# A change to a kernel

A Trainium2 kernel in raw Bass. Each change is traced through the code before it is run; then its result is given, and at the end why.

## The inputs

From the reference program:

~~~python
kernel_name = 'mk_xattn_seq_d1_seqx_r4_1eb0af'
~~~

The reference program's inputs, by name, type and shape:

~~~text
x: float32 [16, 128, 320]
ctx_768: float32 [16, 128, 192]
L0_xattn_Wq: float32 [320, 320]
L0_xattn_Wk: float32 [192, 320]
L0_xattn_Wv: float32 [192, 320]
L0_xattn_Wq_ca: float32 [4, 320]
L0_xattn_Wk_ca: float32 [192, 320]
L0_xattn_Wv_ca: float32 [192, 320]
L0_xattn_Wout: float32 [320, 320]
L0_xattn_b_out: float32 [320]
~~~

## The kernel

This version passes the check below. Parts that the changes do not touch are left out, as marked.

~~~python
from contextlib import ExitStack
import concourse.bass as bass
from concourse import mybir
F32 = mybir.dt.float32
F32R = mybir.dt.float32r
BF16 = mybir.dt.bfloat16
U32 = mybir.dt.uint32
ACT = mybir.ActivationFunctionType
ALU = mybir.AluOpType
AX = mybir.AxisListType
B, S, HID = 16, 128, 320
CAD, T = 192, 4
HEADS = 8
D = HID // HEADS
SCALE = float(D) ** -0.5
KEYS = S - T
PAIRS = B // 2
KC = 3 * D
NC = 3
# ... lines 20 to 26 stand in the diff
M_PART = [0, 0, 0, 1, 1, 2]
CA_PART = [0, 1, 2, 0, 1, 0]
class At:
    def __init__(self, j, a, b, kind):
        self.j, self.a, self.b, self.kind = j, a, b, kind
        self.par = b % 2
    def lin(self, per, off=0):
        if self.a == 0:
            return per * self.b + off
        return self.j * (per * self.a) + (per * self.b + off)
    def half(self, per, off=0):
# ... lines 38 to 42 left out
class Ring:
    def __init__(self, prologue, first, mid, last, epilogue):
        self.lists = dict(prologue=prologue, first=first, mid=mid, last=last, epilogue=epilogue)
    def no(self, at, name):
        n = {k: len(v) for k, v in self.lists.items()}
        if at == "prologue":
            k = self.lists["prologue"].index(name)
            return k, k % 2
        if at == "epilogue":
            k = n["prologue"] + n["first"] + (PAIRS - 2) * n["mid"] + n["last"]
            k += self.lists["epilogue"].index(name)
            return k, k % 2
        k = self.lists[at.kind].index(name)
        if at.kind == "first":
            k += n["prologue"]
# ... lines 58 to 65 stand in the diff
            + late * LATE_A[2] + front * ["QT01"] + late * LATE_A[3] + front * ["V0", "V1"])
def of_d(late, end, front):
    return (front * ["ctxT"] + late * LATE_D[0] + ["PV0"] + end * ["out0"]
# ... lines 69 to 79 stand in the diff
        def sb(name, shape, dt=F32):
            return stack.enter_context(nc.sbuf_tensor(name, shape, dt))
        def ps(name, dt=F32):
            return stack.enter_context(nc.psum_tensor(name, [128, 512], dt))
        def sem(name):
            return stack.enter_context(nc.semaphore(name))
        wq = sb("wq", [KC, NC, QW])
        wk = sb("wk", [CC, 2, QW])
        wv = sb("wv", [CC, 2, HID])
        wk_ca = sb("wk_ca", [CC, 2, PAD])
        wv_ca = sb("wv_ca", [CC, 2, PAD])
        wout = sb("wout", [KC, NC, HID])
        wq_ca = sb("wq_ca", [T, PAD])
        wq_r = [sb(f"wq_r{i}", [KC, NC, QW], F32R) for i in range(2)]
        wk_r = [sb(f"wk_r{i}", [CC, 2, QW], F32R) for i in range(2)]
        wv_r = [sb(f"wv_r{i}", [CC, 2, HID], F32R) for i in range(2)]
        wout_r = [sb(f"wout_r{i}", [KC, NC, HID], F32R) for i in range(2)]
        bias = sb("bias", [128, HID])
# ... lines 98 to 104 stand in the diff
        caT = sb("caT", [CC, 2, B * T])
        caQ = sb("caQ", [S, B * T])
# ... lines 107 to 113 stand in the diff
        v2_blocks = sb("v2_blocks", [KC, NC, B, HT])
        g = sb("g", [KC, NC, B, HT])
        vw = sb("vw", [128, B // 4, HID])
        x_sb = sb("x_sb", [S, 2, 2, PAD])
        ctx_sb = sb("ctx_sb", [S, 2, 2, CAD])
        xb = sb("xb", [S, 2, 2, HID])
        xT = sb("xT", [KC, NC, 2 * S])
        ctxT = sb("ctxT", [CC, 2, 2 * S])
        xT_r = [sb(f"xT_r{i}", [KC, NC, 2 * S], F32R) for i in range(2)]
        ctxT_r = [sb(f"ctxT_r{i}", [CC, 2, 2 * S], F32R) for i in range(2)]
# ... lines 124 to 127 left out
        m_rest = sb("m_rest", [S, 2 * HT])
        m_parts = sb("m_parts", [S, 2, 2 * HT], BF16)
        m_stack = sb("m_stack", [S, 2, HEADS, 32], BF16)
        m_rows = sb("m_rows", [128, 2, 2, S], BF16)
        neg_max = sb("neg_max", [S, HEADS])
        probs = sb("probs", [S, HEADS, S])
        sums = sb("sums", [S, 2, HEADS])
        recip = sb("recip", [S, 2, HEADS])
        probsT = sb("probsT", [S, HEADS, S])
        hs = sb("hs", [S, 4, PAD])
# ... lines 138 to 144 left out
        probs3 = sb("probs3", [S, 2, 2, 4, HT])
        probs3T = sb("probs3T", [128, 2, S])
        out_sb = sb("out_sb", [S, 2, HID])
        scores = [ps("scores0"), ps("scores1")]
# ... lines 149 to 151 left out
        loaded_wqca = sem("loaded_wqca")
        loaded_ca = sem("loaded_ca")
        loaded_wq = sem("loaded_wq")
        loaded_wca = sem("loaded_wca")
        loaded_wout = sem("loaded_wout")
        loaded_wkv = sem("loaded_wkv")
        loaded_bias = sem("loaded_bias")
        loaded_x = [sem("loaded_x0"), sem("loaded_x1")]
        loaded_ctx = [sem("loaded_ctx0"), sem("loaded_ctx1")]
# ... lines 161 to 177 stand in the diff
        d_drained = sem("d_drained")
        scored = sem("scored")
        maxed = sem("maxed")
        exped = sem("exped")
        turned_full = sem("turned_full")
        turned_out = sem("turned_out")
        inverted = sem("inverted")
        max3_made = sem("max3_made")
        exp3_made = sem("exp3_made")
        sum3_made = sem("sum3_made")
        inv3_made = sem("inv3_made")
        probs3_made = sem("probs3_made")
        def g_out(engine, scaled, src, r):
            for c in range(NC):
                heads = 3 if c < 2 else 2
                last = scaled(g[:, r, :, 3 * T * c:3 * T * c + heads * T],
# ... lines 194 to 205 stand in the diff
            with engine.Fori(0, (PAIRS - 2) // 2) as j:
                body(At(j, 2, 1, "mid"))
                body(At(j, 2, 2, "mid"))
            body(At(0, 0, PAIRS - 1, "last"))
        def unit(at, k):
# ... lines 211 to 233 stand in the diff
            def fixed(value):
                return value if isinstance(value, int) else sp.snap(value)
            def body(at):
# ... lines 237 to 240 left out
                if loads:
                    ahead = fixed(at.lin(2, 4))
                    x_used = fixed(RING_D.no(at, "PV1")[0] + 1)
                if at.kind != "first":
                    for b in range(2):
                        sp.wait_ge(d_drained, out_made[b])
# ... lines 247 to 253 stand in the diff
                body(At(j, 2, 2, "mid"))
            body(At(0, 0, PAIRS - 3, "mid"))
            body(At(0, 0, PAIRS - 2, "mid"))
            body(At(0, 0, PAIRS - 1, "last"))
            for b in range(2):
                sp.wait_ge(d_drained, RING_D.no("epilogue", f"out{b}")[0] + 1)
                store(b, B - 2 + b)
            for b in range(2):
                sp.wait_ge(out_free[b], 16 * (PAIRS + 1))
        @block.gpsimd
# ... lines 264 to 277 stand in the diff
                             pattern=[[KC, NC], [-D, HEADS], [0, T]], channel_multiplier=1) \
                .then_inc(made, 1)
            pool.wait_ge(made, 4)
            gp.affine_select(out=hmask[:], in_=hmask[:], compare_op=ALU.is_ge, fill=0.0, base=D - 1,
# ... lines 282 to 301 stand in the diff
                gp.tensor_tensor(rest[:, :], src, parts[:, 0, :], ALU.subtract).then_inc(done, 1)
                pool.wait_ge(done, base + 2)
                gp.tensor_tensor(parts[:, 1, :], rest[:, :], zeros[:, 0:2 * HT], ALU.add) \
                    .then_inc(done, 1)
                pool.wait_ge(done, base + 3)
            def split_r(src, parts, base, done):
                rows, n = src.shape[0], src.shape[1]
                gp.tensor_tensor(parts[0], src, zeros[0:rows, 0:n], ALU.add).then_inc(done, 1)
# ... lines 310 to 330 stand in the diff
                    src = (m_rest[:, :] if part == 2 else m_parts[:, part, :]) \
                        .rearrange("k (bh t) -> k bh t", t=T)
                    if part == 2:
                        less = m_parts[:, 1, :].rearrange("k (bh t) -> k bh t", t=T)
                        gp.tensor_tensor(dst, src, less, ALU.subtract).then_inc(m_step, 1)
                    else:
                        gp.tensor_copy(dst, src).then_inc(m_step, 1)
            def add_bias(par):
# ... lines 339 to 349 stand in the diff
                split_front(at)
                if at.kind != "first":
                    pool.wait_ge(d_drained, RING_D.no(at, "out1")[0] + 1)
                pool.wait_ge(loaded_x[1 - at.par], at.next().half(16, 16))
# ... lines 354 to 357 left out
        def _(act):
            def copy(dst, src, scale=1.0):
                return nc.scalar.activation(dst, src, ACT.Copy, scale=scale)
            def piece(at, name):
# ... lines 362 to 388 stand in the diff
                    if name[:3] == "WqT":
                        c = int(name[3])
                        rows = KC if c < 2 else HID - 2 * KC
                        ins = copy(wqT[0:rows, c, :], src[0:rows, 0:PAD])
                    elif name == "k2T":
                        for j in range(3):
                            ins = nc.scalar.activation(
                                k2_blocks[:, :, :, T * j:T * j + T],
                                src[0:KC, 0:NC * B * T].rearrange("p (c b t) -> p c b t", c=NC, b=B),
# ... lines 398 to 411 stand in the diff
                if name == "xT01":
                    ins = copy(xT[:, 0:2, :], src[0:KC, :].rearrange("p (c n) -> p c n", c=2))
                elif name == "xT2":
# ... lines 415 to 421 stand in the diff
                elif name == "QM":
                    ins = copy(qT[0:KL, par, 2, :], src[0:KL, 0:2 * S], SCALE)
                else:
                    ins = copy(v_sb[0:KEYS, par, int(name[1]), :], src[0:KEYS, 0:HID])
                ins.then_inc(a_drained, 1)
            def turn_out(at, name, dst):
                src = piece(at, name)
                copy(dst, src[0:KC, 0:NC * S].rearrange("p (c n) -> p c n", c=NC)) \
                    .then_inc(a_drained, 1)
            def exps(n, par, keys):
                for half in range(2):
                    act.wait_ge(maxed, n * 2 + (half + 1))
                    for h in range(4 * half, 4 * half + 4):
                        k = h % 4
                        last = nc.scalar.activation(
# ... lines 437 to 452 stand in the diff
                    .then_inc(a_drained, 1)
                turn_out(at, "hsT0", hsT[:, 0])
            def body(at):
# ... lines 456 to 467 left out
                exps(unit(at, 2), 0, KEYS)
                if more:
                    front(at, "QM")
# ... lines 471 to 479 stand in the diff
                act.wait_ge(d_drained, RING_D.no(at, "sc3")[0] + 1)
                nc.scalar.activation(exp3[:], less3[:], ACT.Exp).then_inc(exp3_made, 1)
                if first:
# ... lines 483 to 490 left out
        def _(dve):
            v = nc.vector
            def copy(dst, src):
                return v.tensor_copy(dst, src)
            def piece(at, name):
                n, bank = RING_D.no(at, name)
                dve.wait_ge(d_filled, n + 1)
                return bank_d[bank]
            dve.wait_ge(loaded_ca, 16)
            v.tensor_copy(ca_sel[:, :].rearrange("r (n two) -> r n two", two=2),
                          ca_all[:, :].rearrange("r (n three) -> r n three", three=3)[:, :, 0:2]) \
# ... lines 502 to 528 stand in the diff
                            .broadcast_to([S, B, 4, T])
                            for t in (ca_parts[:, 0, :], ca_parts[:, 1, :], ca_rest[:, :])]
                    if part == 2:
                        v.tensor_tensor(dst, wide[2], wide[1], ALU.subtract).then_inc(ca_split, 1)
                    else:
                        v.tensor_copy(dst, wide[part]).then_inc(ca_split, 1)
            def late(at, step):
                for name in LATE_D[step]:
# ... lines 537 to 542 left out
                    elif name == "v2T":
                        for c in range(NC):
                            ins = v.tensor_tensor(
# ... lines 546 to 549 left out
                                hmask[:, c].unsqueeze(1).broadcast_to([KC, B, HEADS, T]), ALU.mult)
                    elif name[0] == "G":
                        ins = g_out(dve, lambda o, i, s: v.tensor_scalar(o, i, s, None, ALU.mult),
                                    src, int(name[1]))
# ... lines 554 to 561 stand in the diff
                if name == "ctxT":
                    ins = copy(ctxT[:, :, :], src[0:CC, :].rearrange("p (c n) -> p c n", c=2))
                elif name == "KT01":
                    for j in range(3):
                        for c in range(2):
                            ins = v.tensor_scalar(
                                k_blocks[:, par, c, j],
                                src[0:KC, c * 2 * KEYS:(c + 1) * 2 * KEYS]
                                    .rearrange("p (b k) -> p b k", b=2),
                                hmask[:, 0, j, 0:1], None, ALU.mult)
                elif name == "KT2":
                    for j in range(2):
# ... lines 574 to 581 stand in the diff
                ins.then_inc(d_drained, 1)
            def maxima(n, keys):
                for half in range(2):
                    dve.wait_ge(scored, n * 2 + (half + 1))
# ... lines 586 to 588 left out
            def turned_copy(n, keys):
                for half in range(2):
                    dve.wait_ge(turned_full, n * 2 + (half + 1))
# ... lines 592 to 594 left out
            def norm(at, k):
# ... lines 596 to 600 left out
                v.tensor_tensor(hs[:, k, 0:HID].rearrange("q (h d) -> q h d", h=HEADS),
                                src[:, 0:HID].rearrange("q (h d) -> q h d", h=HEADS),
                                recip[:, k % 2, :].unsqueeze(2).broadcast_to([S, HEADS, D]),
                                ALU.mult).then_inc(d_drained, 1)
            def split_hidden(at, b):
                base = 4 * (PAIRS - 1) if at == "epilogue" else at.lin(4, -4)
                dve.wait_ge(a_drained, RING_A.no(at, f"hsT{b}")[0] + 1)
                copy(hsT_r[0][:, b], hsT[:, b]).then_inc(hs_split, 1)
                dve.wait_ge(hs_split, base + (2 * b + 1))
                v.tensor_tensor(hsT_r[1][:, b], hsT[:, b], hsT_r[0][:, b], ALU.subtract) \
                    .then_inc(hs_split, 1)
            def finish(at, b, par):
                src = piece(at, f"out{b}")
                if at == "epilogue":
                    dve.wait_ge(xb_made, B)
                    dve.wait_ge(out_free[b], 16 * PAIRS)
                else:
                    dve.wait_ge(xb_made, at.lin(2))
# ... lines 619 to 637 stand in the diff
                maxima(unit(at, 1), S)
                if more:
                    front(at, "ctxT")
# ... lines 641 to 696 left out
        def _(pe):
            mm = nc.tensor.matmul
            def fill_a(at, name):
                n, bank = RING_A.no(at, name)
                if not (isinstance(n, int) and n < 2):
                    pe.wait_ge(a_drained, n - 1)
                return bank_a[bank]
            def fill_d(at, name):
                n, bank = RING_D.no(at, name)
                if not (isinstance(n, int) and n < 2):
                    pe.wait_ge(d_drained, n - 1)
                return bank_d[bank]
            def got_a(at, name):
                pe.wait_ge(a_drained, RING_A.no(at, name)[0] + 1)
            def got_d(at, name):
                pe.wait_ge(d_drained, RING_D.no(at, name)[0] + 1)
            def turn(dst, src, rows, eye=None):
                return nc.tensor.transpose(dst, src, (ident if eye is None else eye)[0:rows, 0:rows])
# ... lines 715 to 719 left out
            def late(at, step):
                for name in sorted(LATE_A[step] + LATE_D[step], key=LATE_ORDER.index):
                    a = name in LATE_A[step]
                    dst = (fill_a if a else fill_d)(at, name)
                    if name == "caT":
                        for c in range(2):
                            last = turn(dst[0:CC, c * B * T:(c + 1) * B * T],
# ... lines 727 to 735 stand in the diff
                        w = wk_ca if name == "k2T" else wv_ca
                        for c in range(NC):
                            for r in range(2):
                                last = mm(dst[0:KC, c * B * T:(c + 1) * B * T],
# ... lines 740 to 751 left out
                    elif name[:2] == "VW":
                        pe.wait_ge(loaded_wout, 32)
                        got_d(at, "v2T")
                        n = int(name[2])
                        for c in range(NC):
# ... lines 757 to 764 stand in the diff
                    last = turn(dst.bitcast(BF16)[:, b * S:(b + 1) * S],
                                ca_stack[:, 8 * n + b].rearrange("q j n -> q (j n)"), S, ident16)
                return last
            def front(at, name):
                par = 0 if at == "prologue" else 1 - at.par
# ... lines 770 to 773 left out
                if name in ("xT01", "xT2"):
                    if name == "xT01":
                        pe.wait_ge(loaded_x[par], seen)
# ... lines 777 to 780 left out
                elif name == "ctxT":
                    pe.wait_ge(loaded_ctx[par], seen)
# ... lines 783 to 800 left out
                elif name in ("KT01", "KT2"):
                    if name == "KT2":
                        pe.wait_ge(ctx_split, split(2))
# ... lines 804 to 817 left out
                else:
                    pe.wait_ge(m_step, split(9))
                    dst = dst.bitcast(BF16)
                    for b in range(2):
                        for k in range(2):
                            last = turn(dst[:, (2 * b + k) * S:(2 * b + k + 1) * S],
                                        m_stack[:, b, 4 * k:4 * k + 4, :]
# ... lines 825 to 836 stand in the diff
                for half, runs in enumerate((((0, 0, 3), (1, 0, 1)), ((1, 1, 2), (2, 0, 2)))):
                    col = 0
                    for c, j, heads in runs:
                        width, rows = heads * KEYS, KL if c == 2 else KC
# ... lines 841 to 845 left out
            def turn_probs(n, keys):
                for half in range(2):
                    pe.wait_ge(exped, n * 2 + (half + 1))
# ... lines 849 to 861 left out
            def turn_hidden(at, name, k, after):
                dst = fill_a(at, name)
                pe.wait_ge(d_drained, after + 1)
                for c in range(NC):
                    last = turn(dst[0:KC, c * S:(c + 1) * S], hs[:, k, c * KC:(c + 1) * KC], S)
                last.then_inc(a_filled, 1)
            def turn_probs3(at, par):
                dst = fill_a(at, "P3T")
                pe.wait_ge(probs3_made, 2 * PAIRS if at == "epilogue" else at.lin(2))
# ... lines 871 to 873 left out
                last.then_inc(a_filled, 1)
            def project(at, b, group):
# ... lines 876 to 880 left out
                base = 4 * (PAIRS - 1) if at == "epilogue" else at.lin(4, -4)
                pe.wait_ge(hs_split, base + (2 * b + 2))
                for c in range(NC):
                    last = three(dst[:, 0:HID], lambda k: hsT_r[k][:, b, c, :],
# ... lines 885 to 920 stand in the diff
                turn_probs(unit(at, 0), S)
                channel_scores(unit(at, 1), at, 1)
                if more:
                    front(at, "ctxT")
                if not first:
                    prev = RING_D.no(at, of_d(0, 1, more)[0])[0] - 1
                    turn_probs3(at, 1 - at.par)
                    turn_hidden(at, "hsT0", 2, prev)
# ... lines 929 to 935 stand in the diff
                    turn_hidden(at, "hsT1", 3, prev)
                    if more:
                        front(at, "xT01")
                    project(at, 0, group)
                    if more:
                        front(at, "xT2")
                turn_probs(unit(at, 1), S)
# ... lines 943 to 949 stand in the diff
                    project(at, 1, group)
                weigh(at, 1)
                if more:
# ... lines 953 to 1008 left out
~~~

## The check

Each version is built for the chip and then run in the instruction-level simulator with its race detector on. The run must end, and the outputs must be finite and agree with the reference within bounds. A version can fail by a data race, a semaphore race, a deadlock, NaN or inf, wrong values, a read of memory that it has not written, or a refusal by the build. The simulator fills memory that was never written with NaN and refuses most reads of bytes that still belong to an earlier tile.

## Change 1, to the kernel above

~~~diff
--- before.py
+++ after.py
@@ -20,7 +20,7 @@
 PAD = KC * NC
 CC = CAD // 2
 HT = HEADS * T
-QC = 6 * D
+QC = 2 * KC
 QW = HID + HT
 Q_CHUNKS = [slice(0, KC), slice(KC, QC), slice(QC, QW)]
 KL = QW - QC
@@ -58,8 +58,8 @@
             return k, k % 2
         k += n["prologue"] + n["first"] - n["mid"]
         return at.lin(n["mid"], k), (n["mid"] * at.b + k) % 2
-LATE_A = [["k2T", "WqT0", "WqT2"], ["G1"], ["VW0"], ["VW2", "CA1"]]
-LATE_D = [["caT", "v2T", "WqT1"], ["G0", "G2"], ["VW1"], ["VW3"]]
+LATE_A = [["WqT0", "WqT2"], ["k2T"], ["G1", "VW0"], ["VW2"]]
+LATE_D = [["caT", "WqT1"], ["v2T"], ["G0", "G2"], ["VW1", "VW3"]]
 def of_a(late, end, front):
     return (end * ["P3T", "hsT0", "hsT1"] + front * ["xT01", "xT2"] + late * LATE_A[0]
             + late * LATE_A[1] + front * ["QM", "MT"] + ["hs1T0", "hs1T1"]
@@ -69,11 +69,11 @@
             + late * LATE_D[1] + front * ["KT2"] + end * ["out1"] + ["PV1"]
             + front * ["KT01"] + late * LATE_D[2] + front * ["MsT"] + ["PV2"]
             + late * LATE_D[3] + ["sc3", "PV3"])
-LATE_ORDER = ["caT", "k2T", "v2T", "WqT0", "WqT1", "WqT2", "G0", "G1", "G2",
-              "VW0", "VW1", "VW2", "VW3", "CA1"]
-RING_A = Ring(["caQ", "WcaT", "xT01", "xT2", "QM", "MT", "QT01", "V0", "V1"],
+LATE_ORDER = ["caT", "WqT0", "WqT1", "WqT2", "k2T", "v2T", "G0", "G1", "G2",
+              "VW0", "VW1", "VW2", "VW3"]
+RING_A = Ring(["xT01", "xT2", "WcaT", "caQ", "QM", "MT", "QT01", "V0", "V1"],
               of_a(1, 0, 1), of_a(0, 1, 1), of_a(0, 1, 0), ["P3T", "hsT0", "hsT1"])
-RING_D = Ring(["ctxT", "KT2", "KT01", "CA0", "MsT"],
+RING_D = Ring(["ctxT", "CA0", "CA1", "MsT", "KT2", "KT01"],
               of_d(1, 0, 1), of_d(0, 1, 1), of_d(0, 1, 0), ["out0", "out1"])
 def attention(nc, x, ctx, Wq, Wk, Wv, Wq_ca, Wk_ca, Wv_ca, Wout, b_out, out):
     with ExitStack() as stack:
@@ -98,7 +98,6 @@
         ident = sb("ident", [128, 128])
         ident16 = sb("ident16", [128, 128], BF16)
         zeros = sb("zeros", [128, 2 * 2 * S])
-        last_mask = sb("last_mask", [KL, 2])
         hmask = sb("hmask", [KC, NC, HEADS, T])
         ca_all = sb("ca_all", [B * T, CAD])
         ca_sel = sb("ca_sel", [B * T, S])
@@ -107,7 +106,8 @@
         ca_rest = sb("ca_rest", [S, B * T])
         ca_parts = sb("ca_parts", [S, 2, B * T], BF16)
         ca_stack = sb("ca_stack", [S, B, 4, 32], BF16)
-        ca_rows = sb("ca_rows", [128, B, 4, S], BF16)
+        ca_rows = sb("ca_rows", [128, B, S], BF16)
+        ca_now = sb("ca_now", [128, 2, 2, 4, S], BF16)
         wca_t = sb("wca_t", [KC, NC, T])
         wqT = sb("wqT", [KC, NC, PAD])
         k2_blocks = sb("k2_blocks", [KC, NC, B, 3 * T])
@@ -161,17 +161,17 @@
         out_free = [sem("out_free0"), sem("out_free1")]
         zeroed = sem("zeroed")
         made = sem("made")
-        ca_zeroed = sem("ca_zeroed")
         ca_split = sem("ca_split")
-        w_high = sem("w_high")
-        w_low = sem("w_low")
+        w_parts = sem("w_parts")
+        wq_high = sem("wq_high")
+        wq_low = sem("wq_low")
         ctx_split = sem("ctx_split")
         x_split = sem("x_split")
         hs_split = sem("hs_split")
         m_step = sem("m_step")
         xb_made = sem("xb_made")
         ca_picked = sem("ca_picked")
-        wca_copied = sem("wca_copied")
+        wca_step = sem("wca_step")
         a_filled = sem("a_filled")
         a_drained = sem("a_drained")
         d_filled = sem("d_filled")
@@ -194,12 +194,6 @@
                               src[0:KC, c * B * 3 * T:c * B * 3 * T + B * heads * T]
                                   .rearrange("p (b n) -> p b n", b=B), SCALE)
             return last
-        def ca_rows_out(copy, src, n):
-            for j in range(4):
-                last = copy(ca_rows[32 * j:32 * j + 32, 8 * n:8 * n + 8, j, :],
-                            src[32 * j:32 * j + 32, :].bitcast(BF16)
-                                .rearrange("p (b q) -> p b q", b=8))
-            return last
         block = stack.enter_context(nc.Block())
         def pairs(engine, body):
             body(At(0, 0, 0, "first"))
@@ -211,23 +205,28 @@
             return at.lin(4, k)
         @block.sync
         def _(sp):
-            def load_pair(row, par):
+            def load_x(row, par):
                 sp.dma_start(x_sb[:, par, :, 0:HID], x[bass.ds(row, 2)].rearrange("b s h -> s b h")) \
                     .then_inc(loaded_x[par], 16)
+            def load_ctx(row, par):
                 sp.dma_start(ctx_sb[:, par, :, :], ctx[bass.ds(row, 2)].rearrange("b s h -> s b h")) \
                     .then_inc(loaded_ctx[par], 16)
             def store(b, row):
                 sp.dma_start(out[bass.ds(row, 1)].rearrange("b s h -> (b s) h"), out_sb[:, b, :]) \
                     .then_inc(out_free[b], 16)
-            load_pair(0, 0)
+            load_x(0, 0)
             sp.dma_start(ca_all[:, 0:CAD], ctx[:, KEYS:S, :]).then_inc(loaded_ca, 16)
-            sp.dma_start(wq_ca[:, 0:HID], Wq_ca).then_inc(loaded_wqca, 16)
+            load_ctx(0, 0)
+            sp.dma_start(wk[:, :, 0:HID], Wk.rearrange("(c p) n -> p c n", p=CC)) \
+                .then_inc(loaded_wkv, 16)
+            sp.dma_start(wv[:, :, :], Wv.rearrange("(c p) n -> p c n", p=CC)).then_inc(loaded_wkv, 16)
             sp.dma_start(bias[:, :], b_out.partition_broadcast(128)).then_inc(loaded_bias, 16)
             for w2, w2_sb in ((Wk_ca, wk_ca), (Wv_ca, wv_ca)):
                 sp.dma_start(w2_sb[:, :, 0:HID], w2.rearrange("(c p) n -> p c n", p=CC)) \
                     .then_inc(loaded_wca, 16)
-            load_pair(2, 1)
-            sp.wait_ge(zeroed, 2)
+            load_x(2, 1)
+            load_ctx(2, 1)
+            sp.wait_ge(zeroed, 4)
             sp.dma_start(wout[:, 0:2, :], Wout[0:2 * KC, :].rearrange("(c p) n -> p c n", p=KC)) \
                 .then_inc(loaded_wout, 16)
             sp.dma_start(wout[0:HID - 2 * KC, 2, :], Wout[2 * KC:HID, :]).then_inc(loaded_wout, 16)
@@ -247,7 +246,8 @@
                         store(b, before[b])
                 if loads:
                     sp.wait_ge(d_filled, x_used)
-                    load_pair(ahead, at.par)
+                    load_x(ahead, at.par)
+                    load_ctx(ahead, at.par)
             body(At(0, 0, 0, "first"))
             with sp.Fori(0, (PAIRS - 2) // 2 - 1) as j:
                 body(At(j, 2, 1, "mid"))
@@ -264,14 +264,13 @@
         def _(pool):
             gp = nc.gpsimd
             gp.memset(wq[:, 2, :], 0.0).then_inc(zeroed, 1)
-            gp.memset(wout[:, 2, :], 0.0).then_inc(zeroed, 1)
-            gp.memset(wk[:, :, QC:QC + HT], 0.0).then_inc(zeroed, 1)
+            gp.memset(x_sb[:, :, :, HID:PAD], 0.0).then_inc(zeroed, 1)
             gp.memset(wq_ca[:, HID:PAD], 0.0).then_inc(zeroed, 1)
-            gp.memset(x_sb[:, :, :, HID:PAD], 0.0).then_inc(zeroed, 1)
             gp.memset(ident[:], 0.0).then_inc(made, 1)
             pool.wait_ge(made, 1)
             gp.affine_select(out=ident[:], in_=ident[:], compare_op=ALU.not_equal, fill=1.0, base=0,
                              pattern=[[-1, 128]], channel_multiplier=1).then_inc(made, 1)
+            gp.memset(wout[:, 2, :], 0.0).then_inc(zeroed, 1)
             gp.memset(hmask[:], 1.0).then_inc(made, 1)
             pool.wait_ge(made, 3)
             gp.affine_select(out=hmask[:], in_=hmask[:], compare_op=ALU.is_ge, fill=0.0, base=0,
@@ -282,20 +281,9 @@
                              pattern=[[-KC, NC], [D, HEADS], [0, T]], channel_multiplier=-1) \
                 .then_inc(made, 1)
             gp.memset(zeros[:], 0.0).then_inc(made, 1)
-            gp.memset(last_mask[:], 1.0).then_inc(made, 1)
-            pool.wait_ge(made, 7)
-            gp.affine_select(out=last_mask[:], in_=last_mask[:], compare_op=ALU.is_ge, fill=0.0,
-                             base=-HT, pattern=[[-D, 2]], channel_multiplier=1).then_inc(made, 1)
-            pool.wait_ge(made, 8)
-            gp.affine_select(out=last_mask[:], in_=last_mask[:], compare_op=ALU.is_ge, fill=0.0,
-                             base=HT + D - 1, pattern=[[D, 2]], channel_multiplier=-1) \
-                .then_inc(made, 1)
             gp.memset(m_stack[:, :, :, T * len(M_PART):], 0.0).then_inc(made, 1)
             gp.tensor_copy(ident16[:], ident[:]).then_inc(made, 1)
-            for b in range(2):
-                gp.memset(out_sb[:, b, 0:2], 0.0).then_inc(out_free[b], 16)
-            for t in (hs[:, :, HID:PAD], wk_ca[:, :, HID:PAD], wv_ca[:, :, HID:PAD], probs3[:]):
-                gp.memset(t, 0.0).then_inc(made, 1)
+            gp.memset(wk[:, :, HID:QW], 0.0).then_inc(made, 1)
             def split(src, rest, parts, base, done):
                 gp.tensor_tensor(parts[:, 0, :], src, zeros[:, 0:2 * HT], ALU.add).then_inc(done, 1)
                 pool.wait_ge(done, base + 1)
@@ -310,21 +298,17 @@
                 pool.wait_ge(done, base + 1)
                 gp.tensor_tensor(parts[1], src, parts[0], ALU.subtract).then_inc(done, 1)
             def split_front(at):
-                n = (lambda per: 0) if at == "prologue" else (lambda per: at.lin(per, per))
                 pool.wait_ge(d_drained, RING_D.no(at, "ctxT")[0] + 1)
                 split_r(ctxT[:].rearrange("p c n -> p (c n)"),
-                        [t[:].rearrange("p c n -> p (c n)") for t in ctxT_r], n(2), ctx_split)
+                        [t[:].rearrange("p c n -> p (c n)") for t in ctxT_r], at.lin(2, 2), ctx_split)
                 for i, (piece, c) in enumerate((("xT01", slice(0, 2)), ("xT2", slice(2, 3)))):
                     pool.wait_ge(a_drained, RING_A.no(at, piece)[0] + 1)
                     split_r(xT[:, c].rearrange("p c n -> p (c n)"),
                             [t[:, c].rearrange("p c n -> p (c n)") for t in xT_r],
-                            n(4) + 2 * i, x_split)
+                            at.lin(4, 4) + 2 * i, x_split)
             def stack_m(at):
-                if at == "prologue":
-                    base, filled = 0, RING_A.no(at, "MT")[0]
-                else:
-                    base, filled = at.lin(9, 9), RING_A.no(at, "MT")[0]
-                pool.wait_ge(a_drained, filled + 1)
+                base = at.lin(9, 9)
+                pool.wait_ge(a_drained, RING_A.no(at, "MT")[0] + 1)
                 split(m[:, :], m_rest, m_parts, base, m_step)
                 for slot, part in sorted(enumerate(M_PART), key=lambda sp: -sp[1]):
                     dst = m_stack[:, :, :, T * slot:T * slot + T].rearrange("k b h t -> k (b h) t")
@@ -339,11 +323,27 @@
                 for b in range(2):
                     gp.tensor_tensor(xb[:, par, b, :], x_sb[:, par, b, 0:HID], bias[:, :],
                                      ALU.add).then_inc(xb_made, 1)
-            split_front("prologue")
+            def split_weight(w, parts, n):
+                for c in range(w.shape[1]):
+                    cols = w.shape[2]
+                    ins = gp.tensor_tensor(parts[0][:, c], w[:, c], zeros[0:w.shape[0], 0:cols],
+                                           ALU.add)
+                ins.then_inc(w_parts, 1)
+                pool.wait_ge(w_parts, 2 * n + 1)
+                gp.tensor_tensor(parts[1][:], w[:], parts[0][:], ALU.subtract).then_inc(w_parts, 1)
+            pool.wait_ge(loaded_wkv, 32)
+            pool.wait_ge(made, 9)
+            split_weight(wk, wk_r, 0)
+            split_weight(wv, wv_r, 1)
+            for b in range(2):
+                gp.memset(out_sb[:, b, 0:2], 0.0).then_inc(out_free[b], 16)
+            for t in (hs[:, :, HID:PAD], wk_ca[:, :, HID:PAD], wv_ca[:, :, HID:PAD], probs3[:]):
+                gp.memset(t, 0.0).then_inc(made, 1)
+            pool.wait_ge(loaded_wout, 32)
+            split_weight(wout, wout_r, 2)
             pool.wait_ge(loaded_bias, 16)
             pool.wait_ge(loaded_x[0], 16)
             add_bias(0)
-            stack_m("prologue")
             def body(at):
                 if at.kind == "last":
                     return
@@ -362,27 +362,24 @@
                 n, bank = RING_A.no(at, name)
                 act.wait_ge(a_filled, n + 1)
                 return bank_a[bank]
-            def high(dst, src, n):
-                copy(dst[0][:], src[:]).then_inc(w_high, 1)
-            act.wait_ge(zeroed, 3)
-            act.dma_start(wq[:, 0:2, 0:QC], Wq[0:2 * KC, 0:QC].rearrange("(c p) n -> p c n", p=KC)) \
+            act.wait_ge(zeroed, 1)
+            act.dma_start(wq[:, 0:2, 0:HID], Wq[0:2 * KC, :].rearrange("(c p) n -> p c n", p=KC)) \
                 .then_inc(loaded_wq, 16)
-            act.dma_start(wq[:, 0:2, QC + HT:QW],
-                          Wq[0:2 * KC, QC:HID].rearrange("(c p) n -> p c n", p=KC)) \
-                .then_inc(loaded_wq, 16)
-            act.dma_start(wq[0:HID - 2 * KC, 2, 0:QC], Wq[2 * KC:HID, 0:QC]).then_inc(loaded_wq, 16)
-            act.dma_start(wq[0:HID - 2 * KC, 2, QC + HT:QW], Wq[2 * KC:HID, QC:HID]) \
-                .then_inc(loaded_wq, 16)
-            act.dma_start(wk[:, :, 0:QC], Wk[:, 0:QC].rearrange("(c p) n -> p c n", p=CC)) \
-                .then_inc(loaded_wkv, 16)
-            act.dma_start(wk[:, :, QC + HT:QW], Wk[:, QC:HID].rearrange("(c p) n -> p c n", p=CC)) \
-                .then_inc(loaded_wkv, 16)
-            act.dma_start(wv[:, :, :], Wv.rearrange("(c p) n -> p c n", p=CC)).then_inc(loaded_wkv, 16)
-            src = piece("prologue", "caQ")
-            copy(caQ[:, :], src[:, 0:B * T]).then_inc(a_drained, 1)
+            act.dma_start(wq[0:HID - 2 * KC, 2, 0:HID], Wq[2 * KC:HID, :]).then_inc(loaded_wq, 16)
+            act.dma_start(wq_ca[:, 0:HID], Wq_ca).then_inc(loaded_wqca, 16)
+            def split_x(piece_name, chunks, n):
+                src = piece("prologue", piece_name)[0:KC, 0:n * 2 * S].rearrange("p (c n) -> p c n", c=n)
+                copy(xT_r[0][:, chunks, :], src).then_inc(x_split, 1)
+                copy(xT[:, chunks, :], src).then_inc(a_drained, 1)
+            split_x("xT01", slice(0, 2), 2)
+            split_x("xT2", slice(2, 3), 1)
             src = piece("prologue", "WcaT")
             copy(wca_t[:, :, :], src[0:KC, 0:NC * T].rearrange("p (c t) -> p c t", c=NC)) \
                 .then_inc(a_drained, 1)
+            src = piece("prologue", "caQ")
+            copy(caQ[:, :], src[:, 0:B * T]).then_inc(a_drained, 1)
+            act.wait_ge(loaded_wq, 32)
+            copy(wq_r[0][:, :, 0:HID], wq[:, :, 0:HID]).then_inc(wq_high, 1)
             def late(at, step):
                 for name in LATE_A[step]:
                     src = piece(at, name)
@@ -398,14 +395,9 @@
                                 ACT.Copy, scale=hmask[:, 0, j, 0:1])
                     elif name == "G1":
                         ins = g_out(act, copy, src, 1)
-                    elif name == "CA1":
-                        ins = ca_rows_out(copy, src, 1)
                     else:
                         ins = copy(vw[:, int(name[2]), :], src[:, 0:HID])
                     ins.then_inc(a_drained, 1)
-                if step == 0:
-                    act.wait_ge(loaded_wout, 32)
-                    high(wout_r, wout, 3)
             def front(at, name):
                 par = 0 if at == "prologue" else 1 - at.par
                 src = piece(at, name)
@@ -415,7 +407,7 @@
                     ins = copy(xT[:, 2, :], src[0:KC, 0:2 * S])
                 elif name == "MT":
                     ins = copy(m[:, :].rearrange("k (b n) -> k b n", b=2),
-                               src[:, 0:2 * KL].rearrange("k (b n) -> k b n", b=2)[:, :, 0:HT])
+                               src[:, 0:2 * KL].rearrange("k (b n) -> k b n", b=2)[:, :, HID - QC:KL])
                 elif name == "QT01":
                     ins = copy(qT[:, par, 0:2, :], src[0:KC, :].rearrange("p (c n) -> p c n", c=2),
                                SCALE)
@@ -437,16 +429,11 @@
                             probs[:, h, 0:keys], scores[half][:, k * keys:(k + 1) * keys], ACT.Exp,
                             bias=neg_max[:, h:h + 1], accum_out=sums[:, par, h:h + 1])
                     last.then_inc(exped, 1)
-            front("prologue", "xT01")
-            front("prologue", "xT2")
-            act.wait_ge(loaded_wkv, 48)
-            high(wk_r, wk, 0)
-            act.wait_ge(wca_copied, 1)
-            high(wq_r, wq, 1)
-            high(wv_r, wv, 2)
-            for name in ("QM", "MT", "QT01", "V0", "V1"):
+            front("prologue", "QM")
+            front("prologue", "MT")
+            exps(0, 0, S)
+            for name in ("QT01", "V0", "V1"):
                 front("prologue", name)
-            exps(0, 0, S)
             def end_work(at):
                 src = piece(at, "P3T")
                 copy(probs3T[:, :, :], src[:, 0:2 * S].rearrange("p (b n) -> p b n", b=2)) \
@@ -471,9 +458,9 @@
                     front(at, "MT")
                 turn_out(at, "hs1T0", hs1T[:, 0])
                 turn_out(at, "hs1T1", hs1T[:, 1])
-                exps(unit(at, 3), 1, KEYS)
                 if first:
                     late(at, 2)
+                exps(unit(at, 3), 1, KEYS)
                 if more:
                     front(at, "QT01")
                     exps(unit(at, 4), 0, S)
@@ -502,27 +489,18 @@
                 .then_inc(ca_picked, 1)
             dve.wait_ge(ca_picked, 1)
             v.tensor_copy(ca_sel[:, S - 1:S], ca_all[:, CAD - 1:CAD]).then_inc(ca_picked, 1)
-            v.memset(ca_rows[:].bitcast(U32), 0).then_inc(ca_zeroed, 1)
-            v.memset(ca_stack[:, :, :, T * len(CA_PART):], 0.0).then_inc(ca_zeroed, 1)
-            dve.wait_ge(made, 5)
-            dve.wait_ge(loaded_wq, 64)
-            dve.wait_ge(a_drained, RING_A.no("prologue", "WcaT")[0] + 1)
-            v.tensor_tensor(wq[:, :, QC:QC + HT].rearrange("p c (h t) -> p c h t", h=HEADS),
-                            wca_t[:].unsqueeze(2).broadcast_to([KC, NC, HEADS, T]),
-                            hmask[:], ALU.mult).then_inc(wca_copied, 1)
-            def low(dst, src, n):
-                dve.wait_ge(w_high, n + 1)
-                v.tensor_tensor(dst[1][:], src[:], dst[0][:], ALU.subtract).then_inc(w_low, 1)
+            v.memset(ca_now[:].bitcast(U32), 0)
+            v.memset(ca_stack[:, :, :, T * len(CA_PART):], 0.0).then_inc(ca_split, 1)
             def stack_ca():
                 def steps_done(n):
                     dve.wait_ge(ca_split, n)
                 v.tensor_copy(ca_parts[:, 0, :], caQ[:, :]).then_inc(ca_split, 1)
-                steps_done(1)
+                steps_done(2)
                 v.tensor_tensor(ca_rest[:, :], caQ[:, :], ca_parts[:, 0, :], ALU.subtract) \
                     .then_inc(ca_split, 1)
-                steps_done(2)
+                steps_done(3)
                 v.tensor_copy(ca_parts[:, 1, :], ca_rest[:, :]).then_inc(ca_split, 1)
-                steps_done(3)
+                steps_done(4)
                 for slot, part in enumerate(CA_PART):
                     dst = ca_stack[:, :, :, T * slot:T * slot + T]
                     wide = [t.rearrange("q (b t) -> q b t", t=T).unsqueeze(2)
@@ -554,8 +532,6 @@
                     else:
                         ins = copy(vw[:, int(name[2]), :], src[:, 0:HID])
                     ins.then_inc(d_drained, 1)
-                if step == 0:
-                    low(wout_r, wout, 3)
             def front(at, name):
                 par = 0 if at == "prologue" else 1 - at.par
                 src = piece(at, name)
@@ -574,8 +550,12 @@
                         ins = v.tensor_scalar(
                             k_blocks[0:KL, par, 2, j],
                             src[0:KL, 0:2 * KEYS].rearrange("p (b k) -> p b k", b=2),
-                            last_mask[:, j:j + 1], None, ALU.mult)
+                            hmask[0:KL, 0, j, 0:1], None, ALU.mult)
                 else:
+                    row = 0 if at == "prologue" else at.lin(2, 2)
+                    for j in range(4):
+                        rows = slice(32 * j, 32 * j + 32)
+                        copy(ca_now[rows, par, :, j, :], ca_rows[rows, bass.ds(row, 2), :])
                     ins = copy(m_rows[:, :, :, :],
                                src[:, 0:2 * S].bitcast(BF16)
                                    .rearrange("p (b g n) -> p b g n", b=2, g=2))
@@ -619,19 +599,65 @@
                     dve.wait_ge(out_free[b], at.lin(16))
                 v.tensor_tensor(out_sb[:, b, :], src[:, 0:HID], xb[:, par, b, :], ALU.add) \
                     .then_inc(d_drained, 1)
-            front("prologue", "ctxT")
-            low(wk_r, wk, 0)
-            low(wq_r, wq, 1)
+            def split_ctx():
+                src = piece("prologue", "ctxT")[0:CC, :].rearrange("p (c n) -> p c n", c=2)
+                copy(ctxT_r[0][:], src).then_inc(ctx_split, 1)
+                copy(ctxT[:], src).then_inc(d_drained, 1)
+                dve.wait_ge(d_drained, 1)
+                v.tensor_tensor(ctxT_r[1][:], ctxT[:], ctxT_r[0][:], ALU.subtract) \
+                    .then_inc(ctx_split, 1)
+            def low_x(name, chunks):
+                dve.wait_ge(a_drained, RING_A.no("prologue", name)[0] + 1)
+                v.tensor_tensor(xT_r[1][:, chunks], xT[:, chunks], xT_r[0][:, chunks],
+                                ALU.subtract).then_inc(x_split, 1)
+            def place_wca():
+                own = slice(HID, QW)
+                dve.wait_ge(made, 5)
+                dve.wait_ge(a_drained, RING_A.no("prologue", "WcaT")[0] + 1)
+                v.tensor_tensor(wq[:, :, own].rearrange("p c (h t) -> p c h t", h=HEADS),
+                                wca_t[:].unsqueeze(2).broadcast_to([KC, NC, HEADS, T]),
+                                hmask[:], ALU.mult).then_inc(wca_step, 1)
+                dve.wait_ge(wca_step, 1)
+                copy(wq_r[0][:, :, own], wq[:, :, own]).then_inc(wca_step, 1)
+                dve.wait_ge(wca_step, 2)
+                v.tensor_tensor(wq_r[1][:, :, own], wq[:, :, own], wq_r[0][:, :, own],
+                                ALU.subtract).then_inc(wca_step, 1)
+            def stack_m():
+                dve.wait_ge(a_drained, RING_A.no("prologue", "MT")[0] + 1)
+                copy(m_parts[:, 0, :], m[:, :]).then_inc(m_step, 1)
+                dve.wait_ge(m_step, 1)
+                v.tensor_tensor(m_rest[:, :], m[:, :], m_parts[:, 0, :], ALU.subtract) \
+                    .then_inc(m_step, 1)
+                dve.wait_ge(m_step, 2)
+                copy(m_parts[:, 1, :], m_rest[:, :]).then_inc(m_step, 1)
+                dve.wait_ge(m_step, 3)
+                dve.wait_ge(made, 7)
+                wide = [t.rearrange("k (bh t) -> k bh t", t=T)
+                        for t in (m_parts[:, 0, :], m_parts[:, 1, :], m_rest[:, :])]
+                for slot, part in enumerate(M_PART):
+                    dst = m_stack[:, :, :, T * slot:T * slot + T].rearrange("k b h t -> k (b h) t")
+                    if part == 2:
+                        v.tensor_tensor(dst, wide[2], wide[1], ALU.subtract).then_inc(m_step, 1)
+                    else:
+                        copy(dst, wide[part]).then_inc(m_step, 1)
+            split_ctx()
+            low_x("xT01", slice(0, 2))
+            low_x("xT2", slice(2, 3))
+            place_wca()
+            dve.wait_ge(wq_high, 1)
+            v.tensor_tensor(wq_r[1][:, :, 0:HID], wq[:, :, 0:HID], wq_r[0][:, :, 0:HID],
+                            ALU.subtract).then_inc(wq_low, 1)
             dve.wait_ge(a_drained, RING_A.no("prologue", "caQ")[0] + 1)
-            dve.wait_ge(ca_zeroed, 2)
             stack_ca()
-            front("prologue", "KT2")
-            low(wv_r, wv, 2)
-            front("prologue", "KT01")
-            src = piece("prologue", "CA0")
-            ca_rows_out(copy, src, 0).then_inc(d_drained, 1)
+            for n in range(2):
+                src = piece("prologue", f"CA{n}")
+                copy(ca_rows[:, 8 * n:8 * n + 8, :],
+                     src.bitcast(BF16).rearrange("p (b q) -> p b q", b=8)).then_inc(d_drained, 1)
+            stack_m()
             front("prologue", "MsT")
             maxima(0, S)
+            front("prologue", "KT2")
+            front("prologue", "KT01")
             def body(at):
                 more, first = at.kind != "last", at.kind == "first"
                 turned_copy(unit(at, 0), S)
@@ -727,9 +753,9 @@
                                         ca_all[:, c * CC:(c + 1) * CC], B * T)
                     elif name[:3] == "WqT":
                         c = int(name[3])
-                        n, col = (KC, c * KC) if c < 2 else (HID - 2 * KC, QC + HT)
+                        n = KC if c < 2 else HID - 2 * KC
                         for r in range(NC):
-                            last = turn(dst[0:n, r * KC:(r + 1) * KC], wq[:, r, col:col + n], KC)
+                            last = turn(dst[0:n, r * KC:(r + 1) * KC], wq[:, r, c * KC:c * KC + n], KC)
                     elif name in ("k2T", "v2T"):
                         pe.wait_ge(loaded_wca, 32)
                         got_d(at, "caT")
@@ -757,8 +783,6 @@
                             last = mm(dst[:, 0:HID],
                                       v2_blocks[:, c, 4 * n:4 * n + 4, :].rearrange("p b n -> p (b n)"),
                                       wout[:, c, :], start=c == 0, stop=c == NC - 1)
-                    else:
-                        last = turn_ca(dst, 1)
                     last.then_inc(a_filled if a else d_filled, 1)
             def turn_ca(dst, n):
                 for b in range(8):
@@ -825,12 +849,11 @@
                                             .rearrange("q h n -> q (h n)"), S, ident16)
                 last.then_inc(a_filled if a else d_filled, 1)
             def channel_scores(n, at, b):
-                row = at.lin(2, b)
                 for half in range(2):
                     for k in range(4):
                         last = mm(scores[half][:, k * S:(k + 1) * S],
-                                  ca_rows[:, bass.ds(row, 1), k, :].rearrange("p b q -> p (b q)"),
-                                  m_rows[:, b, half, :], start=True, stop=True)
+                                  ca_now[:, at.par, b, k, :], m_rows[:, b, half, :],
+                                  start=True, stop=True)
                     last.then_inc(scored, 1)
             def token_scores(at, b):
                 tok = slice(b * S, (b + 1) * S)
@@ -885,36 +908,37 @@
                                  lambda k: wout_r[k][:, c, :], False, c == NC - 1)
                 last.then_inc(d_filled, 1)
             pe.wait_ge(made, 2)
-            pe.wait_ge(zeroed, 5)
+            pe.wait_ge(zeroed, 3)
+            front("prologue", "xT01")
+            front("prologue", "xT2")
             front("prologue", "ctxT")
-            pe.wait_ge(loaded_ca, 16)
-            pe.wait_ge(ca_picked, 2)
-            dst = fill_a("prologue", "caQ")
-            turn(dst[:, 0:B * T], ca_sel[:, :], B * T).then_inc(a_filled, 1)
             pe.wait_ge(loaded_wqca, 16)
             dst = fill_a("prologue", "WcaT")
             for c in range(NC):
                 last = turn(dst[0:KC, c * T:(c + 1) * T], wq_ca[:, c * KC:(c + 1) * KC], T)
             last.then_inc(a_filled, 1)
-            front("prologue", "xT01")
-            front("prologue", "xT2")
-            pe.wait_ge(w_low, 1)
-            front("prologue", "KT2")
-            pe.wait_ge(w_low, 2)
+            pe.wait_ge(ca_picked, 2)
+            dst = fill_a("prologue", "caQ")
+            turn(dst[:, 0:B * T], ca_sel[:, :], B * T).then_inc(a_filled, 1)
+            pe.wait_ge(wca_step, 3)
+            pe.wait_ge(wq_low, 1)
             front("prologue", "QM")
-            front("prologue", "KT01")
+            pe.wait_ge(ca_split, 4 + len(CA_PART))
+            pe.wait_ge(made, 8)
+            for n in range(2):
+                dst = fill_d("prologue", f"CA{n}")
+                turn_ca(dst, n).then_inc(d_filled, 1)
             front("prologue", "MT")
-            front("prologue", "QT01")
-            pe.wait_ge(ca_split, 3 + len(CA_PART))
-            pe.wait_ge(made, 11)
-            dst = fill_d("prologue", "CA0")
-            turn_ca(dst, 0).then_inc(d_filled, 1)
-            pe.wait_ge(w_low, 3)
-            front("prologue", "V0")
-            front("prologue", "V1")
             front("prologue", "MsT")
             got_d("prologue", "MsT")
             channel_scores(0, At(0, 0, 0, "first"), 0)
+            front("prologue", "QT01")
+            pe.wait_ge(w_parts, 2)
+            front("prologue", "KT2")
+            front("prologue", "KT01")
+            pe.wait_ge(w_parts, 4)
+            front("prologue", "V0")
+            front("prologue", "V1")
             def body(at):
                 more, first = at.kind != "last", at.kind == "first"
                 group = at.half(1) if at.par else at.half(1, -1)
@@ -929,7 +953,7 @@
                 if first:
                     front(at, "xT01")
                     front(at, "xT2")
-                    pe.wait_ge(made, 15)
+                    pe.wait_ge(made, 13)
                     late(at, 0)
                 weigh(at, 0)
                 if not first:
@@ -943,7 +967,7 @@
                 token_scores(at, 0)
                 if first:
                     late(at, 1)
-                    pe.wait_ge(w_low, 4)
+                    pe.wait_ge(w_parts, 6)
                 if more:
                     front(at, "KT2")
                 if not first:
~~~

### Trace

1. Inventory of the diff, in order.
 - `QC = 2 * KC` is 240, as `6 * D` was. The late lists lose `CA1`, move `k2T` and `v2T` to step 1, and move `VW0` to step 2 and `VW3` onto the list with `VW1`. Both rings get a new prologue order; the D prologue grows from 5 to 6.
 - Buffers: `last_mask` goes, `ca_rows` shrinks to [128,16,128] BF16, and `ca_now` [128,2,2,4,128] BF16 is added.
 - Semaphores: `ca_zeroed`, `w_high`, `w_low` and `wca_copied` go; `w_parts`, `wq_high`, `wq_low` and `wca_step` come.
 - SP: loads split into `load_x` and `load_ctx`, wk and wv loaded there, `zeroed` wait 4.
 - Pool: memsets reordered, weights wk, wv and wout split there, prologue splits and `stack_m` removed.
 - ACT: wq and wq_ca DMAs, `split_x`, wq high part, `late(at, 2)` before `exps(unit(at, 3), ...)`.
 - DVE: `split_ctx`, `low_x`, `place_wca`, `stack_m`, both CA pieces, `ca_now` copies in MsT.
 - PE: new prologue order and wait values.

2. Column layout. Columns 0..319 now hold the heads and 320..351 the Wq_ca block; chunk 2 is 240..351, so KL = 112. Rows 0..79 are heads 6 and 7, rows 80..111 the block. `MT` takes `[:, :, HID-QC:KL]`, 80..111, width 32 = HT. `hmask[0:KL, 0, j, 0:1]` is 1 on rows 40j..40j+39 and 0 on 80..111, which replaces `last_mask`. WqT2 reads columns 240..319 with n = 80. Layout is consistent.

3. Are all of wq and wk written? wq chunk 2 is cleared (`zeroed` 1), ACT waits 1 and then loads columns 0..319, and `place_wca` writes `own` in every chunk. DVE waits `made` 5, which Pool raises after the wq memset, so the memset and the `own` write are ordered. `wk[:, :, HID:QW]` is cleared at `made` 9, disjoint from the DMA's 0:HID. Nothing is left unwritten.

4. Counts. `made`: ident 1, 2; hmask 3, 4, 5; zeros 6; m_stack 7; ident16 8; wk 9; four later memsets 13. The waits at 5, 7, 8, 9 and 13 agree. `zeroed`: wq 1, x_sb 2, wq_ca 3, wout 4; PE waits 3 and SP waits 4 before loading wout. `loaded_wkv` has two DMAs (32), `loaded_wq` two (32). `ca_split`: memset 1, copy 2, subtract 3, copy 4, six slots 10; PE waits 4 + 6 = 10. `w_parts` is 2, 4, 6. All match.

5. Shared counters. Prologue `ctx_split` gets 2 from DVE. `x_split` gets 2 from ACT and 2 from DVE; could a wait be met by the wrong mix? Pool's base in the first body is `at.lin(4, 4)` = 4 and its first wait 5, which needs every prologue increment plus its own. The prologue waiter on `x_split` is in left-out lines; a full count of 4 can only be met by all four. `m_step` gets 3 + 6 = 9, and Pool continues from 9.

6. Prologue order against the rings. A: PE fills xT01, xT2, WcaT, caQ, QM, MT, QT01, V0, V1; ACT drains in that order with `exps(0, 0, S)` after MT. D: ctxT, CA0, CA1, MsT, KT2, KT01 on both sides. V1 is n = 8 and waits `a_drained` 7, QT01, behind exps 0. Exps 0 needs maxima 0 and so channel_scores 0, which PE issued earlier. CA0 waits for `stack_ca`, which needs caQ drained and wq_low; neither depends on CA0. DVE's `stack_m` needs MT, filled after both CA pieces that DVE drains first. No cycle.

7. Same-engine hazards on DVE, where the Trainium skill's Vector page says the DRAIN does not make a read-after-write safe. `split_ctx` waits `d_drained` 1 before the subtract; `place_wca` waits 1 and 2; `stack_m` waits 1, 2, 3. The `ca_now` memset has no increment, but the ca_stack memset follows it and `steps_done(2)` is waited on long before MsT. The ca_rows copies precede `stack_m`, whose `m_step` waits follow them before MsT reads ca_rows.

8. `ca_now` indices. Prologue: row 0, par 0, read by At(0,0,0) with par 0. First: `at.lin(2, 2)` = 2 into par 1. At(j,2,1): 4j + 4 into par 0; At(j,2,2): 4j + 6 into par 1, at most 14 with two rows, in bounds. Shapes are [32,2,128] on both sides, starts 32j on both. Block j keeps only rows 32j..32j+31; the rest stays zero, so a matmul picks one head as before. The call for the next pair's unit is left out; the old `at.lin(2, b)` needed the next pair's At there too.

9. Could a copy overwrite `ca_now` while PE still reads it? MsT of pair p writes half 1 - p%2, last read by pair p-1's channel scores. PE issued those before filling MsT, DVE waits `d_filled`, and the PSUM and TensorE pages have matmuls complete in program order. Ordered.

10. Pool's add_bias(0) no longer precedes a prologue `stack_m`. Is its read of x_sb[0] still before SP's reload of that half? SP waits for PV1 of the first body. KT2 precedes PV1 in the D ring, and front KT2 waits `ctx_split`, raised by `split_front(first)` after add_bias(0) on Pool. That restores the order.

11. Weights. The wk split waits the load and `made` 9; zeros has 512 columns, enough for 352 and 320. `pool.wait_ge(w_parts, 2 * n + 1)` separates high from low. PE waits 2 before KT2, 4 before V0, and 6 in the first body before project can run. wq: ACT high after 32, DVE low after `wq_high`, PE on `wca_step` 3 and `wq_low`.

12. ACT's late(2) before exps(3): PE's call is left out, but the D ring puts G0, G2 before MsT and PV2, and exps 3 is awaited by turn_probs 3, expected after PV2. G1 and VW0 need k2T, v2T and WqT, drained in earlier steps. VW0 sorts after G2, matching ring A. A cycle does not appear from the printed lines.

13. Space: ca_rows falls from 16384 to 4096 bytes, ca_now adds 4096; total shrinks.

14. Weighing: no fault followed from any step. The riskiest new access is the `ca_now` copy in MsT, closed by `got_d("prologue", "MsT")` and the `d_filled` wait in `piece`. What remains is the unseen placement of PE's late(2). The forecast is a pass.

Verdict before the run: it passes the check (chance of passing: 84 in 100).

### Result

The version passed the check.

## Why change 1 passed

A near version failed with a data race:

~~~text
PsumBankConflict: PSUM bank conflict (core 0): PE WRITE(scores0) and the earlier PE WRITE(scores0) both use PSUM bank 0, partitions 0-31, and nothing orders them: the earlier instruction is PE instruction #46 and engine PE is only synchronized with PE instructions through #45. PSUM collision: two Tensor Engine matmuls from different row tiles (stationary operands at SBUF partitions 0 and 32, tiling mode 32x128) write the same PSUM bank quadrant (partitions 0-127 and 0-127) without ordering. The PE array runs different row tiles of one tiling mode concurrently; on trn2 this is NRT error 1004 (PSUM_COLLISION) at 4 or more fp32 columns per matmul and silently wrong sums at 1-2 columns.
[cut]
~~~

From that version to this one:

~~~diff
--- before.py
+++ after.py
@@ -108,5 +108,5 @@
         ca_stack = sb("ca_stack", [S, B, 4, 32], BF16)
         ca_rows = sb("ca_rows", [128, B, S], BF16)
-        ca_now = sb("ca_now", [128, 2, 2, S], BF16)
+        ca_now = sb("ca_now", [128, 2, 2, 4, S], BF16)
         wca_t = sb("wca_t", [KC, NC, T])
         wqT = sb("wqT", [KC, NC, PAD])
@@ -490,4 +490,5 @@
             dve.wait_ge(ca_picked, 1)
             v.tensor_copy(ca_sel[:, S - 1:S], ca_all[:, CAD - 1:CAD]).then_inc(ca_picked, 1)
+            v.memset(ca_now[:].bitcast(U32), 0)
             v.memset(ca_stack[:, :, :, T * len(CA_PART):], 0.0).then_inc(ca_split, 1)
             def stack_ca():
@@ -553,5 +554,7 @@
                 else:
                     row = 0 if at == "prologue" else at.lin(2, 2)
-                    copy(ca_now[:, par], ca_rows[:, bass.ds(row, 2), :])
+                    for j in range(4):
+                        rows = slice(32 * j, 32 * j + 32)
+                        copy(ca_now[rows, par, :, j, :], ca_rows[rows, bass.ds(row, 2), :])
                     ins = copy(m_rows[:, :, :, :],
                                src[:, 0:2 * S].bitcast(BF16)
@@ -850,6 +853,6 @@
                     for k in range(4):
                         last = mm(scores[half][:, k * S:(k + 1) * S],
-                                  ca_now[32 * k:32 * k + 32, at.par, b, :],
-                                  m_rows[32 * k:32 * k + 32, b, half, :], start=True, stop=True)
+                                  ca_now[:, at.par, b, k, :], m_rows[:, b, half, :],
+                                  start=True, stop=True)
                     last.then_inc(scored, 1)
             def token_scores(at, b):
~~~

The place that could most easily have broken is the per-head selection in `channel_scores`. The near version sliced the operands by head, `ca_now[32 * k:32 * k + 32, at.par, b, :]` against `m_rows[32 * k:32 * k + 32, b, half, :]`, and wrote all four results into one bank, `scores[half]`. The stationary operands then start at SBUF partitions 0 and 32, so two matmuls are different row tiles; the message names exactly that pair, both writing `scores0`, bank 0. The rule comes from the message and from the Trainium skill's PSUM page: queue order does not keep two row tiles off one bank.

This version reads all 128 partitions, `ca_now[:, at.par, b, k, :]` with `m_rows[:, b, half, :]`, so each matmul has one full-height row tile. Head 4 * half + k is picked by data instead: `v.memset(ca_now[:].bitcast(U32), 0)` clears the buffer, and `copy(ca_now[rows, par, :, j, :], ca_rows[rows, bass.ds(row, 2), :])` fills only rows 32j to 32j+31 of block j. The other rows stay zero and add nothing. `got_d("prologue", "MsT")` orders the first read after those copies.

The trace in hindsight. The forecast was right. Step 8 decided the values: "the rest stays zero, so a matmul picks one head as before". No step tests the row-tile bank conflict, so the full-partition operands, which are the real protection, were noted only as data selection; step 9 treats only the order between PE reads and DVE writes. Step 1 misreads the late lists: `VW0` was already at step 2 and `VW3` at step 3, and it is `G1`, `G0` and `G2` that move to step 2 and `VW1` that moves to step 3. The slip did not touch the forecast, since step 12 uses the new lists correctly. Steps 5, 8 and 12 leaned on left-out lines: the prologue `x_split` waiter, the call for the next pair's unit, and the place of `late(at, 2)` on PE. The run settles those doubts for this build in the simulator; it says nothing of a chip.

To carry over. When a change moves matmul operands between partition slices and full height, check whether matmuls that share a PSUM bank start at different partitions; if zeros replace the slices, check that every row outside the block is cleared and never written.
